# A change to a kernel

A Trainium2 kernel in Tile. Each change is traced through the code before it is run; then its result is given, and at the end why.

## The inputs

From the reference program:

~~~python
kernel_name = 'mk_conv_preact_d4_conv_nchw256_9f6c7f'
~~~

The reference program's inputs, by name, type and shape:

~~~text
x: float32 [4, 256, 64, 64]
L0_conv_conv_w: float32 [256, 256]
L0_conv_bn1_g: float32 [256]
L0_conv_bn1_b: float32 [256]
L0_conv_bn1_m: float32 [256]
L0_conv_bn1_v: float32 [256]
L0_conv_dw_w: float32 [256, 1, 3, 3]
L0_conv_dw_b: float32 [256]
L0_conv_dwbn_g: float32 [256]
L0_conv_dwbn_b: float32 [256]
L0_conv_dwbn_m: float32 [256]
L0_conv_dwbn_v: float32 [256]
L0_conv_off_w: float32 [72, 256]
L0_conv_off_b: float32 [72]
L0_conv_mask_w: float32 [36, 256]
L0_conv_mask_b: float32 [36]
L0_conv_inproj_w: float32 [256, 256]
L0_conv_inproj_b: float32 [256]
L0_conv_outproj_w: float32 [256, 256]
L0_conv_outproj_b: float32 [256]
L0_conv_bn2_g: float32 [256]
L0_conv_bn2_b: float32 [256]
L0_conv_bn2_m: float32 [256]
L0_conv_bn2_v: float32 [256]
L0_conv_se_down_w: float32 [64, 256]
L0_conv_se_down_b: float32 [64]
L0_conv_se_up_w: float32 [256, 64]
L0_conv_se_up_b: float32 [256]
L0_conv_fc1_w: float32 [1024, 256]
L0_conv_fc1_b: float32 [1024]
L0_conv_fc2_w: float32 [256, 1024]
L0_conv_fc2_b: float32 [256]
L1_conv_qkv_w: float32 [768, 256, 1, 1]
L1_conv_qkv_bn_scale: float32 [768]
L1_conv_qkv_bn_bias: float32 [768]
L1_conv_agg_dw_w: float32 [768, 1, 5, 5]
L1_conv_agg_dw_b: float32 [768]
L1_conv_agg_pw_w: float32 [768, 1, 1, 1]
L1_conv_agg_pw_b: float32 [768]
L1_conv_proj_w: float32 [256, 512, 1, 1]
L1_conv_proj_bn_scale: float32 [256]
L1_conv_proj_bn_bias: float32 [256]
L2_conv_weights: float32 [589824, 1]
L3_conv_theta_w: float32 [128, 256]
L3_conv_theta_b: float32 [128]
L3_conv_phi_w: float32 [128, 256]
L3_conv_phi_b: float32 [128]
L3_conv_g_w: float32 [128, 256]
L3_conv_g_b: float32 [128]
L3_conv_wz_w: float32 [256, 128]
L3_conv_wz_b: float32 [256]
~~~

## The kernel

This version passes the check below. Parts that the changes do not touch are left out, as marked.

~~~python
from contextlib import ExitStack
from functools import partial
from itertools import cycle
import concourse.bass as bass
import concourse.tile as tile
from concourse import mybir
from concourse.masks import make_identity
F32 = mybir.dt.float32
I32 = mybir.dt.int32
AF = mybir.ActivationFunctionType
ALU = mybir.AluOpType
AX = mybir.AxisListType
PSUM = bass.MemoryType.PSUM
DRAM = bass.MemoryType.DRAM
P = 128
N, C, H, W = 4, 256, 64, 64
HW = H * W
KT = C // P
NB = HW // 512
NT = HW // P
G, PT = 4, 9
Q = G * PT
CT = 8
NCH = NT // CT
RP, WR, UR, BG = 14, 3, 2, 2
RS, GP = RP * PT, RP * PT + 2
BR, BP, OB = PT * BG, GP * BG, RP + 2
NBLK = HW // BP
TY, TX = H + 2, W + 3
LEADS = 12, 14, 16, 18
# ... lines 31 to 38 stand in the diff
EPS_GN = 1e-5
EPS_ATT = 1e-5
VEC = {}
_at = 0
for _name, _n in (
    ("bn_g", 6), ("bn_v", 6), ("bn_b", 6), ("bn_m", 6), ("dw_b", 2), ("outproj_b", 2),
    ("fc1_b", 8), ("fc2_b", 2), ("se_down_b", 1), ("se_up_b", 2),
    ("qkv_s", 6), ("qkv_b", 6), ("agg_dw_b", 6), ("agg_pw_w", 6), ("agg_pw_b", 6),
    ("proj_s", 2), ("proj_b", 2), ("theta_b", 1), ("phi_b", 1), ("wz_b", 2),
    ("dw3", 18), ("dw5", 150),
):
    VEC[_name] = (_at, _n)
    _at += _n
NVEC = _at
ROWS = {"inproj_b": (0, C), "offmask_b": (C, 3 * Q), "g_b": (C + 3 * Q, P)}
NROWS = C + 3 * Q + P
CON = {"bd": (0, P), "oh": (P, 16), "bx": (P + 16, Q), "by": (P + 16 + Q, CT * Q),
       "gi": (P + 16 + Q + CT * Q, Q), "sel": (P + 16 + 2 * Q + CT * Q, 4 * P),
       "own": (P + 16 + 2 * Q + CT * Q + 4 * P, OB)}
NCON = P + 16 + 2 * Q + CT * Q + 4 * P + OB
class Net:
    def __init__(self, ctx, tc, a, out):
        self.tc, self.nc, self.a, self.out, self.kept = tc, tc.nc, a, out, []
        e = ctx.enter_context
        self.cp = e(tc.tile_pool(name="const", bufs=1, side="left"))
        self.ps1 = e(tc.tile_pool(name="ps1", bufs=1, space=PSUM))
        self.mm = e(tc.tile_pool(name="mm", bufs=3, space=PSUM))
        self.banks, self.alone, self.spare = cycle(["mm"]), False, False
        self.dp = e(tc.tile_pool(name="scratch", bufs=1, space=DRAM))
    def ps(self, name="ps"):
        tag = next(self.banks)
        return (self.mm if tag == "mm" else self.ps1).tile([P, 512], F32, name=name, tag=tag)
    def long(self):
        return self.ps1.tile([P, 512], F32, name="ps", tag=next(self.idle)) if self.alone else self.ps()
    def rsqrt(self, pool, v, eps, cols, name):
        nc = self.nc
        ve = pool.tile([P, cols], F32, name=name + "_ve")
        nc.vector.tensor_scalar(ve, v, eps, None, ALU.add)
        r = pool.tile([P, cols], F32, name=name + "_r")
        nc.scalar.activation(r, ve, AF.Sqrt)
        nc.vector.reciprocal(r, r)
        t = pool.tile([P, cols], F32, name=name + "_t")
# ... lines 81 to 110 left out
    def folded(self, pool, out, w, sc, bi, name):
        nc = self.nc
        n = w.shape[2] // P
        ps = self.ps(name + "_pb")
        for m in range(n):
            for k in range(KT):
                nc.tensor.matmul(ps[:, m:m + 1], w[:, k, m * P:(m + 1) * P], bi[:, k:k + 1], start=k == 0, stop=k == KT - 1)
        add = pool.tile([P, n], F32, name=name + "_add")
        nc.vector.tensor_copy(add, ps[:, 0:n])
        for k in range(KT):
            nc.scalar.activation(out[:, k], w[:, k], AF.Identity, scale=sc[:, k:k + 1])
        return add
    def block(self, pool, src, b, name, **more):
        t = pool.tile([P, KT, 512], F32, name=name, **more)
        self.nc.sync.dma_start(t, src[:, :, b * 512:(b + 1) * 512])
        return t
    def vec(self, name, i=0, n=1):
        at = VEC[name][0] + i
        return self.v[:, at:at + n]
    def con(self, name):
        at, n = CON[name]
        return self.cn[:, at:at + n]
# ... lines 133 to 157 stand in the diff
                if t:
# ... lines 159 to 165 stand in the diff
        nc, cp, a = self.nc, self.cp, self.a
        self.v = cp.tile([P, NVEC], F32, name="vec")
        nc.sync.dma_start(self.v, a["vec"])
        self.cn = cp.tile([P, NCON], F32, name="con")
# ... lines 170 to 177 stand in the diff
        nc.vector.memset(self.ones, 1.0)
        self.bd8 = cp.tile([P, P], F32, name="bd8")
        nc.vector.tensor_scalar(self.bd8, self.con("bd"), 0.125, None, ALU.mult)
        inv = self.rsqrt(cp, self.vec("bn_v", n=6), EPS_BN, 6, "bn")
        nc.vector.tensor_tensor(inv, inv, self.vec("bn_g", n=6), ALU.mult)
        sh = cp.tile([P, 6], F32, name="bn_sh")
        nc.vector.tensor_scalar(sh, self.vec("bn_m", n=6), -1.0, None, ALU.mult)
        nc.vector.tensor_tensor(sh[:, 2:6], sh[:, 2:6], self.vec("dw_b", n=4), ALU.add)
        nc.vector.tensor_tensor(sh, sh, inv, ALU.mult)
        nc.vector.tensor_tensor(sh, sh, self.vec("bn_b", n=6), ALU.add)
        self.inv, self.sh = inv, sh
        self.w5 = self.vec("dw5", n=150).rearrange("p (m t) -> p m t", t=25)
        nc.vector.tensor_tensor(
            self.w5, self.w5, self.vec("agg_pw_w", n=6).unsqueeze(2).to_broadcast([P, 6, 25]), ALU.mult)
        self.w3 = self.vec("dw3", n=18).rearrange("p (k t) -> p k t", t=9)
        nc.vector.tensor_tensor(self.w3, self.w3, inv[:, 2:4].unsqueeze(2).to_broadcast([P, KT, 9]), ALU.mult)
        self.low1 = cp.tile([P, 8], F32, name="low1")
        nc.vector.tensor_scalar(self.low1, self.vec("fc1_b", n=8), SLOPE, None, ALU.mult)
        self.b5 = cp.tile([P, 6], F32, name="b5")
        nc.vector.tensor_tensor(self.b5, self.vec("agg_dw_b", n=6), self.vec("agg_pw_w", n=6), ALU.mult)
        nc.vector.tensor_tensor(self.b5, self.b5, self.vec("agg_pw_b", n=6), ALU.add)
        self.zero = cp.tile([P, TX * 2], F32, name="zero")
# ... lines 200 to 202 left out
        self.tab = [dt([G, TY, TX, 2, 64], F32, name=f"tab{n}") for n in im]
# ... lines 204 to 206 left out
        self.s_d = [dt([HW * PT, G * 5], F32, name=f"sd{n}") for n in im]
        self.w2_d = dt([P, KT, 3, 4, C], F32, name="w2")
        self.w4_d = dt([P, KT, 3, 6, C], F32, name="w4")
    def binarise(self):
        nc = self.nc
        parts = [(k, slice(t, t + 3)) for k in range(KT) for t in range(0, 9, 3)]
        with self.tc.tile_pool(name="bin", bufs=1, side="left") as sp, \
                self.tc.tile_pool(name="bin2", bufs=2, side="left") as bp:
# ... lines 215 to 283 left out
    def convolve(self, n, w, sp, bp, pads, used):
        nc, a = self.nc, self.a
        src = a["x"][n].rearrange("(k p) s -> p k s", p=P)
        st = sp.tile([P, KT, NB, 6], F32, name="st")
        for to, v in self.kept:
            nc.sync.dma_start(to, v)
        xs, self.kept = [], []
        for b in range(NB):
            xs.append(self.block(bp, src, b, "x", bufs=NB))
            self.stats(st, xs[b], b)
            yield 1.5
        sc, bi = yield from self.groupnorm(sp, st, "g0")
# ... lines 296 to 302 left out
        for g in range(G):
# ... lines 304 to 313 left out
        later, now = {}, 0
        def after(lag, f, *args):
            later.setdefault(now + lag, []).append(partial(f, *args))
        def write(to, v):
            if n:
                nc.sync.dma_start(to, v)
            else:
                self.kept.append((to, v))
        def convolved(b, x, yb, m):
# ... lines 323 to 326 left out
            after(1, lambda: nc.scalar.activation(t, ps, AF.Identity, bias=low[:, m:m + 1], scale=SLOPE))
            after(1, lambda: nc.vector.scalar_tensor_tensor(yb[:, m], ps, sh[:, m:m + 1], t, ALU.add, ALU.max))
            after(2, spread, b, yb, m)
        def spread(b, yb, m):
            self.spread({c: p[:, m] for c, p in own.items()}, rw(yb[:, m]), b, 1)
            if m:
                write(self.y_d[n][:, :, b * 512:(b + 1) * 512], yb)
                c, h = divmod(b, 2)
                for ready in [c - 1] * (b > 0 and not h) + [c] * (b == NB - 1):
                    pads.append((n, ready, own.pop(ready)))
        def projected(b, x, yb, xo, j2):
            ps = self.ps().rearrange("p (r o) -> p r o", o=C)
            for r in range(2):
                for h in range(2):
                    at = (4 * h + 2 * j2 + r) * W
                    for k in range(KT):
                        nc.tensor.matmul(ps[64 * h:64 * h + 64, r], yb[:, k, at:at + W], w["iw"][:, k], start=k == 0, stop=k == KT - 1)
            after(1, added, b, x, yb, xo, j2, ps)
        def added(b, x, yb, xo, j2, ps):
            gc = lambda v: v.rearrange("p r (g c) -> p r g c", g=G)
# ... lines 347 to 360 left out
        def steps():
            last = None
            for b in range(NB + 1):
# ... lines 364 to 366 left out
                for m in range(KT):
                    if b < NB:
                        if not m and (not b or b % 2 and b // 2 + 1 < NCH):
# ... lines 370 to 372 left out
                    if last:
                        if not m:
                            xo = bp.tile([P, G, 4, 64], F32, name="xo")
# ... lines 376 to 379 left out
        for cost in steps():
            yield cost
            now += 1
            if now in need:
                while len(own) + len(pads) - len(used) > 2:
                    yield 0
                own[need[now]] = new(need[now])
            for f in later.pop(now, ()):
                f()
    def shifts(self, first, last, mw, bp, pads, used):
        for i in range(first, last):
            while i >= len(pads):
                yield 0
            yield from self.offsets(*pads[i], mw, bp, used)
    def padded(self, pool, k, rows, pad, c, name="pad", **more):
        t = pool.tile([P, k, rows, W + 2 * pad], F32, name=name, **more)
        edges = [t[:, :, :, 0:pad], t[:, :, :, W + pad:]]
        edges += [t[:, :, 0:pad, pad:W + pad]] * (c == 0) + [t[:, :, rows - pad:, pad:W + pad]] * (c == NCH - 1)
# ... lines 398 to 400 left out
    def spread(self, pads, v, b, pad, first=None):
# ... lines 402 to 404 left out
        if first:
            first(own)
        else:
            nc.scalar.copy(own, v)
        if h and c + 1 < NCH:
            nc.scalar.copy(pads[c + 1][:, 0:pad, pad:W + pad], (own if first else v)[:, 8 - pad:8])
        if c and not h:
            nc.scalar.copy(pads[c - 1][:, 16 + pad:, pad:W + pad], (own if first else v)[:, 0:pad])
    def offsets(self, n, c, y, mw, bp, used):
        nc = self.nc
        t = bp.tile([P, KT, 1024], F32, name="t", bufs=1)
        for k in range(KT):
            acc = self.ps1.tile([P, 16, W], F32, name="agg", tag="agg")
            yield from self.depthwise(acc, y[:, k], self.w3[:, k], 3, 16, W, 0, bias=self.sh[:, 2 + k:3 + k])
            yield 2
            nc.scalar.activation(t[:, k], acc.rearrange("p r w -> p (r w)"), AF.Identity, scale=SLOPE)
            yield 2
            nc.vector.tensor_tensor(t[:, k], acc.rearrange("p r w -> p (r w)"), t[:, k], ALU.max)
            yield 3
        used.append(c)
        off = bp.tile([P, CT, 2 * Q], F32, name="off")
        ml = bp.tile([P, CT, Q], F32, name="ml")
        for h in range(2):
            ps = self.ps().rearrange("p (j o) -> p j o", o=P)
            for j in range(4):
                at = (4 * h + j) * P
                for k in range(KT):
                    nc.tensor.matmul(ps[:, j, 0:3 * Q], t[:, k, at:at + P], mw[:, k], start=k == 0, stop=k == KT - 1)
# ... lines 433 to 436 left out
        yield from self.coordinates(bp, n, c, off, ml)
    def coordinates(self, bp, n, c, off, ml):
# ... lines 439 to 445 left out
        nc.vector.scalar_tensor_tensor(tq(loc[:, 1]), o4[:, :, :, 1], float(2 * CT * c), tq(self.con("by")), ALU.add, ALU.add)
# ... lines 447 to 459 left out
        sd = bp.tile([P, CT, PT, G * 5], F32, name="sd")
        gq = lambda v: v.rearrange("p (t g q) -> p t g q", g=G, q=PT)
        nc.vector.tensor_tensor(
            sd.bitcast(I32)[:, :, :, 0:G].rearrange("p t q g -> p t g q"), gq(t1),
            self.con("gi").rearrange("p (g q) -> p g q", q=PT).unsqueeze(1).to_broadcast([P, CT, G, PT]), ALU.add)
        yield 7
        mg = ml.rearrange("p t (g q) -> p (t g) q", q=PT)
        mx = bp.tile([P, CT * G], F32, name="mx")
        bc = lambda v: v.unsqueeze(2).to_broadcast([P, CT * G, PT])
# ... lines 469 to 477 left out
        wt = sd[:, :, :, G:].rearrange("p t q (g a b) -> p t g q a b", g=G, a=2)
        for xt, wx in ((0, w0[:, 0]), (1, loc[:, 0])):
            ax = bp.tile([P, M], F32, name="ax")
            nc.vector.tensor_tensor(ax, wx, mf, ALU.mult)
            for yt, wy in ((0, w0[:, 1]), (1, loc[:, 1])):
                nc.vector.tensor_tensor(wt[:, :, :, :, xt, yt], gq(ax), gq(wy), ALU.mult)
# ... lines 484 to 487 left out
    def sample(self, n, ssum):
        nc, sp = self.nc, self.sp
        table = self.tab[n].rearrange("g y x s c -> (g y x) (s c)")
        blocks, images, at, dp, dT, po, later = {}, {}, {}, {}, {}, {}, {}
        banks = cycle([self.ps1.tile([P, 2, 256], F32, name=name, tag=name) for name in ("acc", "dp")])
        def load(b):
            blocks[b] = sl = sp.tile([P, BR, G * 5], F32, name="sl")
            for h in range(BG):
                rows = self.s_d[n][(b * BG + h) * GP * PT:(b * BG + h + 1) * GP * PT]
                to = sl[:, h * PT:(h + 1) * PT]
                nc.sync.dma_start(to[0:RS], rows[0:RS * PT].rearrange("(r p) f -> p r f", p=RS))
                nc.sync.dma_start(to[RS:P], rows[RS * PT:].rearrange("(p r) f -> p r f", r=PT))
        def weigh(b, r):
            wm = self.gp.tile([P, WR, 4 * G, OB], F32, name="wm", bufs=3)
            def columns(o0, o1):
                for o in range(o0, o1):
                    nc.scalar.activation(wm[:, :, :, o], blocks[b][:, r:r + WR, G:], AF.Copy, scale=self.con("own")[:, o:o + 1])
            return wm, columns
        def gathered(sl, wm, acc, r):
            r4, acc = r % WR, acc[:, r % UR * P:(r % UR + 1) * P]
            g = self.gp.tile([P, G, 256], F32, name="g", bufs=7)
            for i in range(G):
# ... lines 510 to 512 left out
            for x in range(2):
                for i in range(G):
                    nc.tensor.matmul(acc[32 * i:32 * i + 32, :], wm[:, r4, 4 * i + 2 * x:4 * i + 2 * x + 2, :],
                                     g[:, i, x * P:(x + 1) * P], start=x == 0, stop=x == 1)
        def moved(bank, u):
            at[u] = sp.tile([P, UR, P], F32, name="at")
            nc.scalar.copy(at[u].rearrange("p v c -> p (v c)"), bank[:, 0])
        def turned(bank, u):
            dp[u] = bank[:, 1].rearrange("p (v g s o) -> p v g s o", v=UR, g=G, s=2)
            for v in range(UR):
                nc.tensor.transpose(dp[u][:, v].rearrange("p g s o -> p (g s o)"), at[u][:, v], self.ident)
        def spread(b, r, u):
            if b not in dT:
                dT[b] = sp.tile([P, G, BR, OB], F32, name="dT", bufs=1)
# ... lines 527 to 531 left out
        def shared(b):
            v = dT[b].rearrange("p g (h r) o -> p (g h) o r", r=PT)
            both = sp.tile([P, G * BG, 2], F32, name="both")
            nc.vector.tensor_reduce(both, v[:, :, RP:], AX.X, ALU.add)
            later.setdefault(2 * (b * BR + BR + 2), []).append(lambda: nc.scalar.copy(v[:, :, RP:, 0], both))
        def project(b, m):
            po[m] = self.ps("po")
            for k in range(G):
                nc.tensor.matmul(po[m][:, 0:BR * OB], self.ow[:, k, m * P:(m + 1) * P], dT[b][:, k].rearrange("p r o -> p (r o)"), start=k == 0, stop=k == G - 1)
# ... lines 541 to 546 left out
        def finish(b, m):
            ym = images[b][:, m]
            nc.scalar.activation(ym, ym, AF.Identity, bias=self.sh[:, 4 + m:5 + m],
# ... lines 550 to 554 left out
        for _, columns in weights:
            columns(0, OB)
        for i in range(NBLK * BR):
            b, r = divmod(i, BR)
            for f in later.pop(2 * i, ()):
                f()
            if r % UR == 0:
                bank = next(banks)
# ... lines 563 to 565 left out
            if r % WR and i - r % WR + 2 * WR < NBLK * BR:
                if r % WR == 1:
                    weights.append(weigh(*divmod(i - 1 + 2 * WR, BR)))
                weights[2][1]((r % WR - 1) * OB // 2, r % WR * OB // 2)
            if r % UR == UR - 1:
                later.setdefault(2 * i + 1, []).insert(0, partial(moved, bank, i))
# ... lines 572 to 576 left out
                for j, f in todo:
                    later.setdefault(j, []).append(f)
            for f in later.pop(2 * i + 1, ()):
# ... lines 580 to 583 left out
        while later:
            for f in later.pop(min(later)):
                f()
    def feedforward(self, n, ssum, st):
        nc, tc, a = self.nc, self.tc, self.a
        with tc.tile_pool(name=f"fa{n}", bufs=1, side="right") as sp, \
                tc.tile_pool(name=f"fb{n}", bufs=2, side="right") as bp:
# ... lines 591 to 606 left out
            nc.scalar.activation(dn, ps[0:64, 0:1], AF.Relu, bias=self.vec("se_down_b")[0:64])
            yield 2
            ex = sp.tile([P, KT], F32, name="ex")
            for m in range(KT):
                ps = self.ps()
                nc.tensor.matmul(ps[:, 0:1], su[:, m * P:(m + 1) * P], dn, start=True, stop=True)
                nc.scalar.activation(ex[:, m:m + 1], ps[:, 0:1], AF.Sigmoid, bias=self.vec("se_up_b", m))
# ... lines 614 to 627 left out
            for b in range(NB):
# ... lines 629 to 631 left out
                for m in range(4 * KT):
# ... lines 633 to 636 left out
                    nc.scalar.activation(t, ps, AF.Identity, bias=self.low1[:, m:m + 1], scale=SLOPE)
                    leave()
                    waits.append(partial(hidden, hm, m, ps, t))
                    yield 2.5
                leave()
                for m in range(KT):
                    ps = self.ps()
                    for k in range(4 * KT):
                        nc.tensor.matmul(ps, f2[:, k, m * P:(m + 1) * P], hm[:, k], start=k == 0, stop=k == 4 * KT - 1)
                        if k % 4 == 3:
                            leave()
                            yield 5
                    waits.append(partial(total, b, m, ps, xy))
            leave()
    def layer1(self, n, st, st2):
        nc, tc, a = self.nc, self.tc, self.a
        rw = lambda v: v.rearrange("p (r w) -> p r w", w=W)
        fl = lambda v: v.rearrange("p r w -> p (r w)")
        with tc.tile_pool(name=f"la{n}", bufs=1, side="right") as sp, \
                tc.tile_pool(name=f"lb{n}", bufs=2, side="right") as bp:
            qw = sp.tile([P, KT, 3 * C], F32, name="qw")
            nc.sync.dma_start(qw, a["qkv_wT"])
            pw = sp.tile([P, 4, C], F32, name="pw")
            nc.sync.dma_start(pw, a["proj_wT"])
            sc, bi = yield from self.groupnorm(sp, st, "g1")
            qb = self.folded(sp, qw, qw, sc, bi, "g1")
            nc.vector.tensor_tensor(qb, qb, self.vec("qkv_s", n=6), ALU.mult)
            nc.vector.tensor_tensor(qb, qb, self.vec("qkv_b", n=6), ALU.add)
# ... lines 665 to 671 stand in the diff
                nonlocal count
                count += chains
                if later and (not alone or count % every or not chains):
                    todo = later.pop(0)
# ... lines 676 to 685 stand in the diff
                    now = [it[i - k] for k, it in enumerate(items) if 0 <= i - k < len(it)]
                    later.append(lambda now=now: [f() for f in now])
                    later[-1].cost = 1.1
            sums = self.ps1.tile([P, 2, 2, P], F32, name="vk", tag="vk")
            ks = [sp.tile([P, 2, NB], F32, name=f"ks{t}") for t in range(2)]
            ready = []
            def rows():
                for t, tiles in enumerate(((2, 4), (3, 5), (0, 1))):
                    new = lambda c: [self.padded(bp, 1, 20, 2, c, f"pad{i}", bufs=room(3) + (alone and i)) for i in range(2)]
                    pads = {0: new(0)}
                    for b in range(NB):
                        c, h = divmod(b, 2)
                        x = self.block(bp, self.x3_d[n], b, "xr")
                        if h and c + 1 < NCH:
                            pads[c + 1] = new(c + 1)
                        got = []
                        for i, m in enumerate(tiles):
                            ps = self.ps()
                            for k in range(KT):
                                nc.tensor.matmul(ps, qw[:, k, m * P:(m + 1) * P], x[:, k], start=k == 0, stop=k == KT - 1)
                            if alone:
                                yield
                            bn = {"bias": qb[:, m:m + 1], "scale": self.vec("qkv_s", m)}
                            dst = {j: p[i][:, 0] for j, p in pads.items()}
                            if t < 2:
                                v = bp.tile([P, 512], F32, name="v", tag=f"v{i}")
                                added = {} if i else {"accum_out": ks[t][:, 0, b:b + 1]}
                                nc.scalar.activation(v, ps, AF.Relu, **bn, **added)
                                self.spread(dst, rw(v), b, 2)
                                got.append(v)
                            else:
                                self.spread(dst, None, b, 2, lambda own: nc.scalar.activation(own, rw(ps), AF.Relu, **bn))
                            if i:
                                if got:
                                    outer(t, 0, *got, t == 0 and b == 0, False)
                                for j in [c - 1] * (b > 0 and not h) + [c] * (b == NB - 1):
# ... lines 722 to 733 stand in the diff
                end(out, done, relu, **more)
            def end(out, done, relu, **more):
                if relu:
                    later.append(lambda: nc.scalar.activation(out, out, AF.Relu, **more))
                done(out)
            def outer(t, kind, kv, vv, first, last):
                at = [slice(i, i + 256) for i in range(0, kv.shape[1], 256)]
                kts, pts = [], []
                def turned(cs):
                    pt = self.ps("pt").rearrange("p (s j c) -> p s j c", s=2, j=2)
                    pts.append(pt)
                    for j in range(2):
                        nc.tensor.transpose(pt[:, 0, j], kv[:, cs][:, j * P:(j + 1) * P], self.ident)
                        nc.tensor.transpose(pt[:, 1, j], vv[:, cs][:, j * P:(j + 1) * P], self.ident)
                def copied(i):
                    kts.append(bp.tile([P, 2, 2, P], F32, name="kt", tag="kt", bufs=room(4, 2)))
                    nc.scalar.copy(kts[i], pts[i])
                def added(i):
                    for j in range(2):
                        nc.tensor.matmul(sums[:, t, kind], kts[i][:, 1, j], kts[i][:, 0, j],
                                         start=first and i + j == 0, stop=last and i + 1 == len(at) and j == 1,
                                         skip_group_check=True)
                def both(i):
                    if i < len(at):
                        turned(at[i])
                        copied(i)
                    if i:
                        added(i - 1)
                if alone:
                    staged([(partial(turned, cs), partial(copied, i), partial(added, i)) for i, cs in enumerate(at)])
                else:
                    later.extend(partial(both, i) for i in range(len(at) + 1))
            def summed(t):
                ln = bp.tile([P, 2, P], F32, name="ln", tag="v1")
                pc = self.ps("comb").rearrange("p (e o) -> p e o", e=2)
                for kind in range(2):
                    j = 2 * kind + t
                    nc.vector.tensor_tensor(ln[:, kind], sums[:, t, kind], self.con("bd"), ALU.mult)
                    kk = sp.tile([P, 1], F32, name=f"kk{j}")
                    nc.vector.tensor_reduce(kk, ks[t][:, kind, 0:(NB, NCH)[kind]], AX.X, ALU.add)
                    for h in range(2):
                        nc.vector.tensor_scalar(ld[:, j, h, 16 * h:16 * h + 16], self.con("oh"), kk, None, ALU.mult)
                for kind in range(2):
                    nc.tensor.matmul(pc[:, kind], ln[:, kind], pw[:, 2 * kind + t], start=True, stop=True)
                    nc.vector.tensor_copy(pw[:, 2 * kind + t], pc[:, kind])
            def output(c, qp, aq):
                nonlocal every
                every = 3
                qh = [[q[:, 2 + 8 * h:10 + 8 * h, 2:W + 2] for q in qp] + [v[:, 8 * h:8 * h + 8, :] for v in aq] for h in range(2)]
                rd, pd, xv, ot, pb, pr = [], [], [], {}, {}, {}
                spare = cycle(["mm", "vk"])
                def dens():
                    pd.append(self.ps("den"))
                    for h in range(2):
                        for j in range(4):
                            nc.tensor.matmul(pd[0][32 * j:32 * j + 32], ld[:, j, h], qh[h][j], start=h == 0, stop=h == 1)
                def inverse():
                    rd.append(bp.tile([P, 512], F32, name="rd", tag="v1"))
                    nc.vector.tensor_scalar(rd[0], pd[0], EPS_ATT, None, ALU.add)
                    nc.vector.reciprocal(rd[0], rd[0])
                def head(h, j):
                    if not j:
                        xv.append(self.block(bp, self.x3_d[n], 2 * c + h, "xq", bufs=room(1)))
                    hs, i = slice(64 * (j // 2), 64 * (j // 2) + 64), 2 * h + j % 2
                    vk = alone and next(spare) == "vk"
                    pb[h, j] = self.ps1.tile([P, 512], F32, name="rden", tag="vk") if vk else self.ps("rden")
                    nc.tensor.matmul(pb[h, j], self.con("sel")[hs, i * P:(i + 1) * P], rd[0][hs], start=True, stop=True)
                def scaled(h, j):
                    ot[h, j] = bp.tile([P, 512], F32, name="ot", tag="kt", bufs=room(4, 2))
                    nc.vector.tensor_tensor(rw(ot[h, j]), qh[h][j], rw(pb[h, j]), ALU.mult)
                def proj(h, m):
                    pr[h, m] = self.ps()
                    for j in range(4):
                        nc.tensor.matmul(pr[h, m], pw[:, j, m * P:(m + 1) * P], ot[h, j], start=j == 0, stop=j == 3)
                def relu(h, m):
                    ps, pr[h, m] = pr[h, m], bp.tile([P, 512], F32, name="pr", tag="v0")
                    nc.scalar.activation(pr[h, m], ps, AF.Relu, bias=self.vec("proj_b", m), scale=self.vec("proj_s", m))
# ... lines 811 to 817 left out
                outs = {(h, m): (partial(proj, h, m), partial(relu, h, m), partial(summed, h, m)) for h in range(2) for m in range(KT)}
                none = ()
                if alone:
# ... lines 821 to 829 left out
            def chains():
                for _ in range(3 * NCH):
                    while not ready:
                        next(made)
                        yield None
                    t, tiles, c, pd = ready.pop(0)
                    got = {}
                    def done(i, v, t=t, c=c, pd=pd, got=got):
                        got[i] = v
                        if len(got) < 2:
                            return
                        if t == 2:
                            return output(c, pd, [got[0], got[1]])
                        outer(t, 1, fl(got[0]), fl(got[1]), False, c == NCH - 1)
                        if c == NCH - 1:
                            later.append(partial(summed, t))
                    for i, m in enumerate(tiles):
                        more = {} if t == 2 or i else {"accum_out": ks[t][:, 1, c:c + 1]}
                        yield pd[i], m, ("ak", "av")[i], partial(done, i), t == 2 or not i, more
            made, number = rows(), 0
            if alone:
                for _ in range(8):
                    next(made)
                    yield step(0.5)
                    yield step(0.5)
            them = chains()
            def chain():
# ... lines 857 to 877 stand in the diff
        nc, tc = self.nc, self.tc
        with tc.tile_pool(name=f"ca{n}", bufs=1, side=side) as sp, \
                tc.tile_pool(name=f"cb{n}", bufs=2, side=side) as bp:
            w = sp.tile([P, KT, 3, 4, C], F32, name="w2")
            nc.sync.dma_start(w, self.w2_d)
            sc, bi = yield from self.groupnorm(sp, st, "g2")
            add = lambda out, a, b, op=ALU.add: (nc.gpsimd if self.alone else nc.vector).tensor_tensor(out, a, b, op)
            def normed(b):
                lo, hi = max(8 * b - 1, 0), min(8 * b + 9, H)
                xp = bp.tile([P, KT, 10, W + 2], F32, name="xp", bufs=1)
                for v in [xp[:, :, :, 0:1], xp[:, :, :, W + 1:]] + [xp[:, :, 0:1, 1:W + 1]] * (b == 0) \
                        + [xp[:, :, 9:10, 1:W + 1]] * (b == NB - 1):
                    nc.vector.memset(v, 0.0)
                for k in range(KT):
                    v = xp[:, k, lo - 8 * b + 1:hi - 8 * b + 1, 1:W + 1]
                    nc.sync.dma_start(v, self.x4_d[n][:, k, lo * W:hi * W].rearrange("p (r w) -> p r w", w=W))
                    nc.scalar.activation(v, v, AF.Identity, bias=bi[:, k:k + 1], scale=sc[:, k:k + 1])
                d = xp.rearrange("p k r (x d) -> p k r x d", d=2)
                return [d[:, :, :, c // 2:c // 2 + W // 2, c % 2] for c in range(4)]
            def parts(d):
                v = bp.tile([P, 4, KT, 10, W // 2], F32, name="xd")
                add(v[:, 0], d[0], d[2], ALU.subtract)
# ... lines 900 to 915 left out
            before, made = [], []
            for d in parts(normed(0)):
                yield 2
            for b in range(NB):
                v, xv = d, self.block(bp, self.x4_d[n], b, "x4")
                ahead = iter(())
                for m in range(KT):
                    for half in range(2):
                        ps = self.long().rearrange("p (e q) -> p e q", e=2)
                        for i in range(12):
# ... lines 926 to 928 left out
                            if i % 3 == 2:
                                if before and (i > 5 or not self.alone):
                                    before.pop()()
                                if i == 5 and b + 1 < NB:
                                    if not (m or half):
                                        ahead = parts(normed(b + 1))
                                    elif half:
                                        d = next(ahead)
                                yield 1.4
                        before.append(partial(leave, b, m, half, ps, xv))
            before.pop()()
    def layer2_fours(self, n, st, st3):
        nc, tc = self.nc, self.tc
        R, V = 16, W // 4
        with tc.tile_pool(name=f"ca{n}", bufs=1, side="right") as sp, \
                tc.tile_pool(name=f"cb{n}", bufs=2, side="right") as bp:
# ... lines 945 to 949 left out
            def loaded(c):
                lo, hi = max(R * c - 1, 0), min(R * c + R + 1, H)
                xp = bp.tile([P, KT, R + 2, W + 4], F32, name="xp")
                for v in [xp[:, :, :, 0:1], xp[:, :, :, W + 1:]] + [xp[:, :, 0:1, 1:W + 1]] * (c == 0) \
                        + [xp[:, :, R + 1:, 1:W + 1]] * (c == NCH - 1):
# ... lines 955 to 959 left out
            def normed(inner):
                for k in range(KT):
                    nc.scalar.activation(inner[k], inner[k], AF.Identity, bias=bi[:, k:k + 1], scale=sc[:, k:k + 1])
            def parts(xp, add):
# ... lines 964 to 966 left out
                new = lambda name, **more: bp.tile([P, 2, KT, R + 2, V], F32, name=name, **more)
# ... lines 968 to 1007 left out
            sc, bi = yield from self.groupnorm(sp, st, "g2")
# ... lines 1009 to 1014 left out
            for c in range(NCH):
                xv = bp.tile([P, KT, 1024], F32, name="x4")
                nc.sync.dma_start(xv, self.x4_d[n][:, :, c * 1024:(c + 1) * 1024])
                now, v, ahead = v, [], None
                for m in range(KT):
                    for e in range(3):
                        ps = self.long().rearrange("p (e q) -> p e q", e=2)
                        for i in range(12):
# ... lines 1023 to 1025 left out
                            if i % 3 == 2:
                                if before and i > 5:
                                    before.pop()()
                                if i == 5 and c + 1 < NCH:
                                    if not (m or e):
                                        xp, inner = loaded(c + 1)
                                    elif not m and e == 1:
                                        normed(inner)
                                        ahead = parts(xp, nc.gpsimd.tensor_tensor)
                                    else:
                                        a = next(ahead)
                                        v += [a] if a is not None else []
                                yield 1.4
                        before.append(partial(leave, c, m, e, ps, xv))
            before.pop()()
    def layer3(self, n, st, wide=False):
        nc, tc, a = self.nc, self.tc, self.a
        M = HW // 4
        with tc.tile_pool(name=f"na{n}", bufs=1, side="left") as sp, \
                tc.tile_pool(name=f"nb{n}", bufs=2, side="left") as bp:
# ... lines 1046 to 1053 left out
            sc, bi = yield from self.groupnorm(sp, st, "g3")
# ... lines 1055 to 1076 left out
            def first(b):
                x = self.block(bp, self.x5_d[n], b, "x5", tag="pT")
                ps = self.ps()
                for k in range(KT):
                    nc.tensor.matmul(ps, tw[:, k], x[:, k], start=k == 0, stop=k == KT - 1)
                nc.scalar.activation(th[:, b * 512:(b + 1) * 512], ps, AF.Identity, bias=tb)
                m1 = bp.tile([P, KT, 256], F32, name="m1", tag="pe")
                v = x.rearrange("p k (x d) -> p k x d", d=2)
                nc.vector.tensor_tensor(m1, v[:, :, :, 0], v[:, :, :, 1], ALU.max)
                v = m1.rearrange("p k (r d x) -> p k r d x", d=2, x=W // 2)
                xq = bp.tile([P, KT, P], F32, name="xq", tag="m2")
                nc.vector.tensor_tensor(xq.rearrange("p k (r x) -> p k r x", x=W // 2),
                                        v[:, :, :, 0], v[:, :, :, 1], ALU.max)
                return xq
            def then(b, xq):
# ... lines 1092 to 1096 left out
                nc.scalar.activation(ph[:, b * P:(b + 1) * P], ps[:, 0:P], AF.Identity, bias=fb)
                nc.vector.tensor_tensor(gt[:, b, 0:P], ps[:, P:2 * P], gb, ALU.add)
            xq = None
            for b in range(NB + 1):
                last, xq = xq, first(b) if b < NB else None
                yield 3 if xq is not None else 0.5
                if last is not None:
                    then(b - 1, last)
                    yield 3
            tv = th.rearrange("p (n j) -> p j n", j=NT)
            for b in range(NB):
                m2 = bp.tile([P, 512], F32, name="m2")
                for j in range(4):
                    if not wide and not self.spare:
                        s = [self.ps("s") for _ in range(2)]
# ... lines 1112 to 1114 left out
                    else:
                        s = [self.ps1.tile([P, 512], F32, name="s", tag=tag) for tag in ("acc", "dp")]
# ... lines 1117 to 1123 left out
                    for i in range(2):
                        nc.scalar.activation(pe[:, i * 512:(i + 1) * 512], s[i], AF.Exp, bias=mx[:, 2:3])
# ... lines 1126 to 1144 left out
                for k in range(KT):
                    ps = self.ps()
                    nc.tensor.matmul(ps, ww[:, k * P:(k + 1) * P], m2, start=True, stop=True)
                    nc.scalar.activation(r[:, k], r[:, k], AF.Identity, bias=bi1[:, k:k + 1], scale=sc1[:, k:k + 1])
                    nc.vector.tensor_tensor(r[:, k], r[:, k], ps, ALU.add)
                nc.sync.dma_start(self.out[n, :, b * 512:(b + 1) * 512].rearrange("(k p) s -> p k s", p=P), r)
    def run(self):
        self.setup()
        tile = lambda name, shape: self.cp.tile(shape, F32, name=name)
# ... lines 1154 to 1159 left out
        def second(n):
            yield from conv(n)
            yield from pooled(n)
        def beside(steps, number, *works):
            spent, open_ = [0] * len(works), set(range(len(works)))
            def advance(share):
                for j in sorted(open_):
                    work, total, lo, hi = works[j]
                    while j in open_ and lo <= share and spent[j] < total * (share - lo) / (hi - lo) or share >= hi:
                        cost = next(work, None)
                        if cost is None:
                            open_.discard(j)
                        if not cost:
                            break
                        spent[j] += cost
            for i, _ in enumerate(steps, 1):
                advance(i / number)
            while any(works[j][3] <= 1 for j in open_):
                advance(1)
        rounds = NBLK * BR
        E = mybir.EngineType
        ordered = lambda: self.tc.manual_schedule(engines={E.PE, E.DVE, E.Activation, E.Pool})
# ... lines 1182 to 1187 stand in the diff
                w = self.weights(wp)
                pads, used = [], []
                convolved = (y for i in range(1, N) for y in self.convolve(i, w, sp, bp, pads, used))
                shifted = lambda first, last: (self.shifts(first, last, w["mw"], bp, pads, used), (last - first) * OFFSETS)
                beside(range(64), 64, (self.convolve(0, w, sp, bp, pads, used), CONVOLVE, 0, 1), (*shifted(0, 1), 0.3, 1))
                with ordered():
                    beside(self.sample(0, ssum[0]), rounds, (convolved, (N - 1) * CONVOLVE, 0, 0.96), (*shifted(1, N * NCH), 0, 1))
            with ordered():
                beside(self.sample(1, ssum[1]), rounds, (self.binarise(), BINARY, 0, 0.2), *behind(0))
                for n in range(2, N):
                    beside(self.sample(n, ssum[n]), rounds, *behind(n - 1), (second(n - 2), SECOND, BEGUN, END))
        self.idle, self.alone, self.spare = cycle(["acc", "dp"]), True, True
        rest = pooled(N - 2)
        with ordered():
            beside(range(STEPS), STEPS, (feeds[N - 1], FEED, 0, 0.27), (linear(N - 1), LAST, 0.27, 1), (conv(N - 2), CONV2, 0.27, 0.53), (rest, POOLED, 0.53, 1.02))
        self.spare = False
        self.idle = cycle(["acc", "dp", "vk"])
        fours = self.layer2_fours(N - 1, st[2][1], st[3][1])
        beside(range(STEPS), STEPS, (fours, CONV, 0, 1), (rest, 60, 0, 1))
        self.banks = cycle(["mm", "mm", "mm", "vk"])
        for _ in pooled(N - 1, True):
            pass
# ... lines 1210 to 1212 left out
def arrays(x, **w):
# ... lines 1214 to 1219 left out
    def cols(v):
# ... lines 1221 to 1223 left out
    vec = {f"bn_{s}": np.concatenate([cols(w[f"{l0}{k}_{s}"]) for k in bn], 1) for s in "gvbm"}
    for k in ("dw_b", "outproj_b", "fc1_b", "fc2_b", "se_up_b"):
        vec[k] = cols(w[l0 + k])
    vec["se_down_b"] = np.concatenate([w[l0 + "se_down_b"], np.zeros(64, np.float32)])[:, None]
    vec["qkv_s"] = cols(w[l1 + "qkv_bn_scale"][perm])
    vec["qkv_b"] = cols(w[l1 + "qkv_bn_bias"][perm])
    for k in ("agg_dw_b", "agg_pw_w", "agg_pw_b"):
        vec[k] = cols(w[l1 + k].reshape(-1)[perm])
    vec["proj_s"] = cols(w[l1 + "proj_bn_scale"])
    vec["proj_b"] = cols(w[l1 + "proj_bn_bias"])
    for k in ("theta_b", "phi_b", "wz_b"):
        vec[k] = cols(w[l3 + k])
    vec["dw3"] = w[l0 + "dw_w"].reshape(KT, P, 9).transpose(1, 0, 2).reshape(P, -1)
    vec["dw5"] = w[l1 + "agg_dw_w"].reshape(3 * C, 25)[perm].reshape(6, P, 25).transpose(1, 0, 2).reshape(P, -1)
    assert all(vec[k].shape == (P, n) for k, (_, n) in VEC.items())
# ... lines 1239 to 1251 left out
    rows = np.concatenate([w[l0 + "inproj_b"], w[l0 + "off_b"], w[l0 + "mask_b"], w[l3 + "g_b"]])
    return {
# ... lines 1254 to 1256 left out
        "rows": asc(np.broadcast_to(rows, (P, NROWS))),
# ... lines 1258 to 1260 left out
        "outproj_wT": asc(np.tile(w[l0 + "outproj_w"].T.reshape(G, 64, C).transpose(1, 0, 2), (2, 1, 1))),
# ... lines 1262 to 1273 left out
def kernel(**inputs):
    import numpy as np
    import concourse.bacc as bacc
    from concourse.bass_utils import run_bass_kernel_spmd
# ... lines 1278 to 1286 left out
~~~

## The check

Each version is built for the chip and then run in the instruction-level simulator with its race detector on. The run must end, and the outputs must be finite and agree with the reference within bounds. A version can fail by a data race, a semaphore race, a deadlock, NaN or inf, wrong values, a read of memory that it has not written, or a refusal by the build. The simulator fills memory that was never written with NaN and refuses most reads of bytes that still belong to an earlier tile. Tile gives a tile its slot at its first write; tiles of one tag take their slots in the order in which the code first writes them, while other ready work may be reordered; a deadlock over slots is found when the kernel is built.

## Change 1, to the kernel above

~~~diff
--- before.py
+++ after.py
@@ -31,8 +31,10 @@
 SLOPE = 0.01
 CONVOLVE, OFFSETS, BINARY = NB * 9 + 26, 60, 92
 FEED = NB * 40 + 8
-LINEAR, LAST = 956, 582
+LINEAR, LAST = 956, 514
 STEPS, BEGUN, END = 900, 0.22, 0.98
+LEAD, FETCH = 3, 8
+TAPS = 25 - LEAD
 CONV2, POOLED = 191, 376.5
 CONV, SECOND = 150, 568
 EPS_BN = 1e-5
@@ -133,25 +135,25 @@
     def row(self, name):
         at, n = ROWS[name]
         return self.rows[:, at:at + n]
-    def depthwise(self, acc, src, w, k, rows, cols, r0, bias=None, step=lambda cost: cost, out=None):
+    def depthwise(self, acc, src, w, k, rows, cols, r0, bias=None, step=lambda cost: cost, out=None, begun=0, lead=None):
         nc = self.nc
-        for t in range(k * k):
+        for t in range(begun, k * k):
             s = src[:, r0 + t // k:r0 + t // k + rows, t % k:t % k + cols]
             wt = w[:, t:t + 1]
             if t:
                 to = acc if out is None or t < k * k - 1 else out
-                nc.vector.scalar_tensor_tensor(to, s, wt, acc, ALU.mult, ALU.add)
+                nc.vector.scalar_tensor_tensor(to, s, wt, acc if t > begun else lead, ALU.mult, ALU.add)
             elif bias is not None:
                 nc.vector.tensor_scalar(acc, s, wt, bias, ALU.mult, ALU.add)
             else:
                 nc.vector.tensor_scalar(acc, s, wt, None, ALU.mult)
             if self.alone or t % 3 == 2 or t == k * k - 1:
                 yield step(1.3 if self.alone else 3.9)
-    def products(self, pool, acc, src, w, k, rows, cols, r0, bias, step):
+    def products(self, pool, acc, src, w, k, rows, cols, r0, bias, step, taps=None):
         nc = self.nc
-        made = []
-        for t in range(k * k + 3):
-            if t < k * k:
+        made, taps = [], taps or k * k
+        for t in range(taps + 3):
+            if t < taps:
                 s = src[:, r0 + t // k:r0 + t // k + rows, t % k:t % k + cols]
                 m = pool.tile([P, rows, cols], F32, name="m", tag="product", bufs=3) if t else acc
                 made.append(m)
@@ -159,7 +161,7 @@
                     nc.scalar.activation(m, s, AF.Copy, scale=w[:, t:t + 1])
                 else:
                     nc.scalar.activation(m, s, AF.Identity, bias=bias, scale=w[:, t:t + 1])
-            if 2 <= t <= k * k:
+            if 2 <= t <= taps:
                 nc.gpsimd.tensor_tensor(acc, acc, made[t - 1], ALU.add)
             yield step(0.5)
     def setup(self):
@@ -170,8 +172,6 @@
         nc.sync.dma_start(self.cn, a["con"])
         self.rows = cp.tile([P, NROWS], F32, name="rows")
         nc.sync.dma_start(self.rows, a["rows"])
-        self.ow = cp.tile([P, G, C], F32, name="ow")
-        nc.sync.dma_start(self.ow, a["outproj_wT"])
         self.ident = cp.tile([P, P], F32, name="ident")
         make_identity(nc, self.ident)
         self.ones = cp.tile([P, P], F32, name="ones")
@@ -665,7 +665,8 @@
             yield 6
             ld = sp.tile([P, 4, 2, 32], F32, name="ld")
             nc.vector.memset(ld, 0.0)
-            later, count, aside, every = [], 0, None, 2
+            later, count, aside, ahead, every = [], 0, None, None, 2
+            then, lead, wanted = None, None, False
             alone = self.alone
             room = lambda bufs, more=1: bufs + more * alone
             def step(cost, chains=False):
@@ -676,10 +677,15 @@
                     todo()
                     cost += 0 if alone else getattr(todo, "cost", 0)
                 if chains:
-                    if count % 8 == 6 if alone else count in LEADS:
+                    if count % 7 == 5 if alone else count in LEADS:
                         next(made, None)
-                    if count % 2 and aside:
+                    at = count % TAPS
+                    if aside and (2 * at) % 3 < 2:
                         next(aside, None)
+                    if wanted and at >= FETCH:
+                        fetched()
+                    if ahead and at % 2:
+                        next(ahead, None)
                 return cost
             def staged(items):
                 for i in range(len(items) + max(map(len, items)) - 1):
@@ -722,12 +728,18 @@
                                     ready.append((t, tiles, j, [p[:, 0] for p in pads.pop(j)]))
                             if not alone:
                                 yield
-            def aggregate(pd, i, name, done, relu=True, **more):
+            def aggregate(pd, i, name, done, relu=True, lead=None, **more):
                 acc = self.ps1.tile([P, 16, W], F32, name="agg", tag="agg")
                 out = bp.tile([P, 16, W], F32, name=name, tag="ag", bufs=3)
                 yield from self.depthwise(acc, pd, self.w5[:, i], 5, 16, W, 0, bias=self.b5[:, i:i + 1],
-                                          step=lambda cost: step(cost, True), out=out)
+                                          step=lambda cost: step(cost, True), out=out, begun=LEAD * alone, lead=lead and lead[0])
                 end(out, done, relu, **more)
+            def begun(pd, i, *_):
+                made = []
+                def taps():
+                    made.append(bp.tile([P, 16, W], F32, name="lead", bufs=1))
+                    yield from self.products(bp, made[0], pd, self.w5[:, i], 5, 16, W, 0, self.b5[:, i:i + 1], lambda cost: cost, LEAD)
+                return made, taps()
             def products(pd, i, name, done, relu=True, **more):
                 out = bp.tile([P, 16, W], F32, name=name, tag="av2", bufs=3)
                 yield from self.products(bp, out, pd, self.w5[:, i], 5, 16, W, 0, self.b5[:, i:i + 1], lambda cost: cost)
@@ -857,21 +869,37 @@
                 while not (args := next(them)):
                     yield step(3)
                 return args
-            while number < 6 * NCH:
-                count = 0 if not alone and number % 2 == 0 else count
+            def fetched():
+                nonlocal then, lead, ahead, wanted
+                then = next(them)
+                if then:
+                    wanted = False
+                    lead, ahead = begun(*then)
+            def first():
+                while wanted:
+                    fetched()
+                    yield step(0.5)
+                for _ in ahead or ():
+                    yield step(0.5)
+                return then, lead
+            if alone:
+                wanted = True
+                for i in range(4 * NCH):
+                    (*args, more), mine = yield from first()
+                    ahead = None
+                    if not i % 2:
+                        *slow, smore = yield from chain()
+                        aside = products(*slow, **smore)
+                    wanted = i + 1 < 4 * NCH
+                    yield from aggregate(*args, lead=mine, **more)
+                    if i % 2:
+                        for _ in aside:
+                            pass
+            while not alone and number < 6 * NCH:
+                count = 0 if number % 2 == 0 else count
                 *args, more = yield from chain()
-                if alone:
-                    *slow, smore = yield from chain()
-                    aside = products(*slow, **smore)
-                    yield from aggregate(*args, **more)
-                    *args, more = yield from chain()
-                    yield from aggregate(*args, **more)
-                    for _ in aside:
-                        pass
-                    number += 3
-                else:
-                    yield from aggregate(*args, **more)
-                    number += 1
+                yield from aggregate(*args, **more)
+                number += 1
             while later:
                 yield step(1.2 if alone else 1)
     def layer2(self, n, st, st3, side="left"):
@@ -1182,6 +1210,8 @@
         behind = lambda n: [(feeds[n], FEED, 0, BEGUN), (linear(n), LINEAR, BEGUN, END), (feeds[n + 1], 1, END, 2)]
         with self.tc.tile_pool(name="gather", bufs=2, side="left") as self.gp, \
                 self.tc.tile_pool(name="samp", bufs=2, side="left") as self.sp:
+            self.ow = self.sp.tile([P, G, C], F32, name="ow", bufs=1)
+            self.nc.sync.dma_start(self.ow, self.a["outproj_wT"])
             with self.tc.tile_pool(name="pw", bufs=1, side="right") as wp, \
                     self.tc.tile_pool(name="pa", bufs=1, side="right") as sp, \
                     self.tc.tile_pool(name="pb", bufs=2, side="right") as bp:
~~~

### Trace

1. Hunks in order.
 - Constants: `LAST` 582 to 514; `LEAD, FETCH = 3, 8`; `TAPS` = 22.
 - `depthwise`: can begin at tap `begun`, adding onto `lead` there.
 - `products`: gains `taps`; uses tag "product" (3 bufs).
 - `setup` / `run`: `self.ow` moves from the const pool to "samp".
 - `layer1.step`: rows advance on `count % 7 == 5` (was `% 8 == 6`), `aside` on 2 of 3 steps, `ahead` on odd `at`, a fetch from `at` 8.
 - `aggregate`/`begun`: new tile "lead", bufs=1.
 - `fetched`/`first` and the driver: 4*NCH = 16 fast chains, 8 slow ones.

2. Is `depthwise` right with begun 0? At t=0 it writes `acc`; at t=1, `acc if t > begun else lead` gives `acc`. With begun 3, tap 3 reads `mine[0]`, an SBUF tile, against an SBUF `s`, and writes PSUM `acc`: one output, no PSUM input, legal for VectorE. `first()` drains `ahead` before `aggregate` starts, so `made[0]` exists and holds taps 0 to 2: `2 <= t <= taps` adds made[1] and made[2]. The values hold.

3. Do the chains count out? 16 fetches plus 8 slow is 24 = 6*NCH, in the order fast, slow, fast as before. `more` is unpacked last, and `begun(pd, i, *_)` absorbs the rest. "product" tiles: each generator holds at most two while it writes and one while paused, three in all. "lead" is bufs=1, but its successor is written after `at` 9, past the read at tap 3 (`at` 1). These close.

4. `self.ow` is loaded in "samp" by DMA before `sample` reads it. All three printed `sample` calls sit inside that pool block (the third is in the loop). Closed.

5. Now the pace of `later`, which is popped once per odd `count` (`count % every`, every = 2). An aggregate is now 22 counts, so 11 pops rather than 12.5. What is queued? `outer(t, 0, ...)` on 512 columns gives two staged items of three, hence 4 entries. `outer(t, 1, ...)` on 1024 columns gives 6. Each k chain's relu gives 1. Rows queue 4 entries per 14 counts (7 pops); chains queue 7 per 29.3 counts (14.7 pops). The load is 0.57 + 0.48 = 1.05 per pop. It was 0.5 + 0.42 = 0.92. The queue now falls behind while t < 2.

6. Which slots depend on that queue? `v = bp.tile([P, 512], F32, name="v", tag=f"v{i}")` takes the pool's 2 bufs. Number the blocks B = 0..15 over t = 0, 1. v0 of block B+2 needs the slot of block B, freed only by both `turned` calls on block B (entries e0 and e1). Is e1 always emitted before v0 of B+2?

7. Row times. Eight `next(made)` run at the start, each with two pops, and leave `later` empty. The 9th is at count 5. At count 8 the fetch of chain 2 finds `ready` empty, so counts 8 and 9 force the 10th and 11th. Then call n comes at 12 + 7(n-12). Block B's v0 is written in call 2B+2, its outer queued in call 2B+3. Queue times: B7 47, B8 61, B9 75, B10 89, B11 103. v0 of B11 is at 96, v0 of B12 at 110.

8. Chain ends. The slow chain makes 15 advances per aggregate and ends on its 29th, at `at` 21 of its second aggregate. Pair 0: relu at 22, six entries at 43. Pair 1: relu at 44, six at 66. Pair 2: chain 4 is slow, relu at 87; chain 5 ends at 88 and queues six.

9. The queue by hand. At 41 it is empty. The six entries of 43 and the relu of 44 go at 45 to 57; B7 at 59 to 65; B8 at 67 to 73; the six of 66 at 75 to 85; B9 at 87, 89, 91, 93; the relu of 87 at 95; the six of 88 at 97 to 107. Then B10e0 goes at 109 and B10e1 at 111. Yet v0 of B12 is emitted at 110, with v0 of B10 and B11 holding both slots. So a ScalarE write stands in program order before the transposes that free its slot.

10. Can TensorE reach those transposes anyway? `with ordered()` fixes the order of PE and Activation through `manual_schedule(engines={E.PE, E.DVE, E.Activation, E.Pool})`. The transposes of e1 need a new `self.ps("pt")`, with `self.banks` still `cycle(["mm"])` and 3 bufs. The three earlier holders in first-write order are:
 - ps of B12 i=0 (count 103), read by the waiting activation itself;
 - pt of B10e0 (count 109), freed by `copied(0)`, which is issued inside e1 on ScalarE, behind that activation;
 - ps of B12 i=1 (count 110), read by a still later ScalarE activation.
 None can be freed. ScalarE waits on TensorE's second `turned`; that waits on an mm slot only ScalarE can free. `ordered()` fixes ScalarE's order, so none of this work overtakes the waiting activation.

11. Does the same arithmetic condemn the old pace? There the rows came at 6 + 8(n-9), and pair pushes at 50, 75 and 100. B8e1 went at 95 against v0 of B10 at 110; B9e1 at 117 against v0 of B11 at 126. The old order has slack there, so the model separates the versions.

12. Pads, briefly: pad0 has 4 bufs. The fifth is written at 47 after chain 0 ends at 22, the seventh at 89 after the slow chain's last read at 81, the tenth at 173 after 169. No cycle there.

13. Weighing: the arithmetic of the split taps is sound and the chain order is kept. The faster rows and shorter aggregates let the `later` queue lag, until block 12's v0 is asked for before block 10's second transposes, with all three mm banks held behind it. The cycle lies in the emitted order, so it does not depend on timing. The forecast is a slot deadlock, met when the kernel is built. The remaining doubt is the left-out lines of `layer1`.

Verdict before the run: it deadlocks (chance of passing: 13 in 100).

### Result

The version deadlocked.

~~~text
DeadlockException: Deadlock detected!
Tile xq_56868 (needed by I-56869, InstDMACopy from kernel.py::127) is waiting for a slot of tag 'xq' (without tag= or offset=, a tile's tag is its name) of pool 'lb3' (bufs=2); all of that tag's slots are held by xq_56407, xq_56492.
Tile v_54533 (needed by I-54534, InstActivation from kernel.py::719) is waiting for a slot of tag 'v0' of pool 'lb3' (bufs=2); all of that tag's slots are held by v_54223, v_54368.
Tile pt_54552 (needed by I-54553, InstMatmult from kernel.py::758) is waiting for a slot of tag 'mm' of pool 'mm' (bufs=3); all of that tag's slots are held by ps_54468, ps_54537, pt_54524.
Tile xr_54957 (needed by I-54958, InstDMACopy from kernel.py::127) is waiting for a slot of tag 'xr' (without tag= or offset=, a tile's tag is its name) of pool 'lb3' (bufs=2); all of that tag's slots are held by xr_54613, xr_54800.
If the tiles on a line above must be live at the same time, raise bufs= for their tag or give some of them another tag.
  line 1313, in kernel: with tile.TileContext(nc) as tc:
~~~

## Trying a fix

Steps 9 and 10 found it: v_54533 waits on tag 'v0', held by v_54223 and v_54368, while pt_54552 waits on 'mm', held by ps_54468, ps_54537 and pt_54524. Step 5's load of 1.05 needs more pops; initial `every` 3 supplies them without more memory.

~~~diff
--- before.py
+++ after.py
@@ -666,5 +666,5 @@
             ld = sp.tile([P, 4, 2, 32], F32, name="ld")
             nc.vector.memset(ld, 0.0)
-            later, count, aside, ahead, every = [], 0, None, None, 2
+            later, count, aside, ahead, every = [], 0, None, None, 3
             then, lead, wanted = None, None, False
             alone = self.alone
~~~

Two pops per three counts cut the load to about 0.79. Recounted, block 10's second transposes come near count 100, before block 12's v0 at 110. `output` already sets `every = 3`, and queue order stays. Remaining risks are the tight pads, block 10's pair at 201 after 198, the left-out output stages, and a race that the deadlock hid. The printed counts favour a pass. Chance of passing: 75 in 100.

The patched version passed the check.

The pass confirms that denser pops remove the cycle; the patched version was not run on a chip. It takes the cycle out of the emitted order and keeps the aggregates of 22 counts and the row call every 7. Like the version before the change, it rests on pace alone: nothing in it ties a row's write of `v` to the emptying of `later`. It gives up only the sparser spacing of `later` before `output`. In the forecast, "block 10's pair at 201" should read pad pair 10, counted from 0 (the eleventh in the count of step 12); block 10 is another count. The run tested neither that margin nor the left-out output stages separately.

## Why change 1 failed

The rule comes from the code and the message: where `ordered()` fixes the engines' order, an instruction that frees a slot must not be held, in its own engine's order or through waits on other engines and slots, by one that waits for that slot. Here the freeing transposes wait for an `mm` slot, and every holder of that tag is freed only by ScalarE work at or behind the waiting write of `v`. Nothing ties a row's write of `v` to the emptying of `later`. Before the change only the pace protected these lines: 25 counts an aggregate and a row call every 8 left the queue at 0.92 entries per pop.

On a chip. The build stops while the instructions are being ordered, so no program exists and nothing reaches a chip.

The trace in hindsight. The forecast was right, by the right cause. Steps 5, 9 and 10 decided it, and they hold.

Step 11 has a false count, which did not decide the verdict. It missed a forced row call in the old version: at count 50 its driver asks for chain 4, whose chunk is ready only after the 15th call, so `chain` makes that call there with one extra pop, and the later rows come 8 counts sooner than 6 + 8(n-9). B8e1 then goes at 93 against v0 of B10 at 102, and B9e1 at 101 against v0 of B11 at 118, so the old order still has slack.

Step 13 kept a doubt about left-out lines of `layer1`; the result settles that they do not break the cycle. The block numbers are a recount; the message prints none.

To carry over. When a change shortens the loop that drains a deferred-work queue or speeds up what fills it, recount entries against pops, and compare each slot's next write with the count at which its freeing entry is emitted under a fixed engine order.
